# A change to a kernel

A Trainium2 kernel in raw Bass. Each change is traced through the code before it is run; then its result is given, and at the end why.

## The inputs

The reference program's inputs, by name, type and shape:

~~~text
L0_attn_x: float32 [1, 2048, 128]
L0_attn_W_q: float32 [128, 1024]
L0_attn_W_k: float32 [128, 1024]
L0_attn_W_v: float32 [128, 1024]
L0_attn_W_o: float32 [1024, 128]
L0_ffn_router_w: float32 [8, 128]
L0_ffn_expert_bias: float32 [8]
L0_ffn_w1: float32 [8, 256, 128]
L0_ffn_w3: float32 [8, 256, 128]
L0_ffn_w2: float32 [8, 128, 256]
L0_ffn_sw1: float32 [2, 256, 128]
L0_ffn_sw3: float32 [2, 256, 128]
L0_ffn_sw2: float32 [2, 128, 256]
L1_attn_A_log: float32 [128, 16]
L1_attn_W_delta: float32 [128, 128]
L1_attn_W_B: float32 [128, 16]
L1_attn_W_C: float32 [128, 16]
L1_attn_ln_gamma: float32 [128]
L1_attn_ln_beta: float32 [128]
L1_attn_W_ctx: float32 [128, 128]
L1_attn_context_scale: float32 []
L1_attn_W_imp: float32 [128, 128]
L1_ffn_Wr: float32 [128, 8]
L1_ffn_W1: float32 [8, 128, 512]
L1_ffn_b1: float32 [8, 512]
L1_ffn_W2: float32 [8, 512, 128]
L1_ffn_b2: float32 [8, 128]
~~~

## The kernel

This version passes the check below. Parts that the changes do not touch are left out, as marked.

~~~python
from contextlib import ExitStack
import concourse.bass as bass
from concourse import mybir
P = 128
D = 128
T = 2048
NT = T // P
GT = 4
G = GT * P
NG = NT // GT
H, DK = 16, 64
NP = H // 2
E0, NSH, HID = 8, 2, 256
NS = 16
LAG = 3
RS = 4
E1, FF = 8, 512
NF = FF // P
EPS = 1e-5
EULER = 2.718281828459045
ARENA = 20480
F32 = mybir.dt.float32
# ... lines 23 to 25 left out
ALU = mybir.AluOpType
ACT = mybir.ActivationFunctionType
AX = mybir.AxisListType
STAGE1 = ("q0", "q1", "k0", "k1", "v0", "v1", "kt0", "kt1", "a0", "a1", "a2", "a3")
JOBS = ("w0", "w1", "q0", "q1", "b0", "b1", "b2", "b3", "k0", "k1", "wt0", "wt1",
        "v0", "v1", "kt0", "kt1", "o0", "o1", "a0", "a1", "a2", "a3", "y")
RING = 6
def bank_of(job):
    return JOBS.index(job) % RING
def use_of(slot, job, last=NT):
    b = bank_of(job)
    mine = [j for j in JOBS if bank_of(j) == b]
    first = [j for j in mine if j in STAGE1]
    if isinstance(slot, int) and slot == 0:
        return first.index(job) + 1
    if isinstance(slot, int) and slot == last:
        mine_last = [j for j in mine if j not in STAGE1]
        return len(first) + (last - 1) * len(mine) + mine_last.index(job) + 1
    return (slot - 1) * len(mine) + (len(first) + mine.index(job) + 1)
class Steps:
    def __init__(self, eng, sem, base=0):
        self.eng, self.sem, self.base, self.n = eng, sem, base, 0
    def mark(self, ins):
        ins.then_inc(self.sem, 1)
        self.n += 1
    def wait(self):
        self.eng.wait_ge(self.sem, self.base + self.n)
def sandwich(nc, a, out):
    with ExitStack() as ctx:
        def sb(name, shape, dt=F32):
            return ctx.enter_context(nc.sbuf_tensor(name, shape, dt))
        def sem(name):
            return ctx.enter_context(nc.semaphore(name))
        bank = [ctx.enter_context(nc.psum_tensor(f"bank{i}", [P, G], F32)) for i in range(8)]
# ... lines 60 to 63 left out
        neg_half = sb("neg_half", [P, NT])
# ... lines 65 to 68 left out
        xT = sb("xT", [P, T])
# ... lines 70 to 77 left out
        r_val = sb("r_val", [P, GT, D])
# ... lines 79 to 93 left out
        bias = sb("bias", [P, NT, E0])
# ... lines 95 to 101 left out
        W_delta = sb("W_delta", [P, D])
        W_BC3 = sb("W_BC3", [P, 96])
# ... lines 104 to 109 left out
        state = sb("state", [P, NS])
        y_stats = sb("y_stats", [P, GT, 6])
        y_mv = sb("y_mv", [P, GT, 2])
        y_var = sb("y_var", [P, GT])
        y_rstd, y_bias = sb("y_rstd", [P, NG, GT]), sb("y_bias", [P, NG, GT])
        t_rstd, t_bias = sb("t_rstd", [P, NG, GT]), sb("t_bias", [P, NG, GT])
        wait_slot = sb("wait_slot", [P, 1])
        bc = sb("bc", [96, T], BF16)
        bc_mid = sb("bc_mid", [96, G], BF16)
        Wr = sb("Wr", [P, E1])
        b1s = sb("b1s", [P, 2, NF])
        b2s = sb("b2s", [1, 2 * D])
        pooled = sb("pooled", [P, 2])
        pool_part = sb("pool_part", [P, NG])
        lg = sb("lg", [1, 8])
        top8 = sb("top8", [1, 8])
        idx8 = sb("idx8", [1, 8], U32)
        dif = sb("dif", [1, 4])
        wrow = sb("wrow", [1, 2])
        wts = sb("wts", [P, 2])
        attention_only = ExitStack()
        arena = attention_only.enter_context(nc.sbuf_tensor("arena", [P, ARENA], F32))
        at = [0]
        def part(n):
            at[0] += n
            assert at[0] <= ARENA
            return arena[:, at[0] - n:at[0]]
# ... lines 137 to 150 left out
        def mx(name, shape, dt=F32):
            return mixture_only.enter_context(nc.sbuf_tensor(name, shape, dt))
# ... lines 153 to 161 left out
        arena = sb("arena_late", [P, ARENA])
        at[0] = 0
        delta, dx, y_T = [part(T) for _ in range(3)]
        drive = part(RS * G).rearrange("p (b t) -> p b t", b=RS)
        c_sb = part(RS * G).rearrange("p (b t) -> p b t", b=RS)
        hs = part(RS * G).rearrange("p (b t) -> p b t", b=RS)
        hc = part(RS * G).rearrange("p (b t) -> p b t", b=RS)
        at[0] -= RS * G
        soft = part(T)
        bc_rest = hs[0:96, 0, :]
        y_n, z_T, ctx_v = [arena[:, i * 2 * G:(i + 1) * 2 * G].rearrange("p (b t) -> p b t", b=2)
                           for i in range(3)]
        B_bank = (0, 1, 6, 7)
        delta_g = part(G)
        at[0] = 0
        w1s = part(2 * FF).rearrange("p (k f) -> p k f", k=2)
        w2s = part(2 * FF).rearrange("p (k d) -> p k d", k=2)
        w2w = part(2 * FF).rearrange("p (v d) -> p v d", v=2 * NF)
        hg = [part(G) for _ in range(2 * NF)]
# ... lines 181 to 187 left out
        ssm_in = sem("ssm_in")
# ... lines 189 to 193 left out
        xn_ready = sem("xn_ready")
        xT_filled = sem("xT_filled")
        xT_ready = sem("xT_ready")
# ... lines 197 to 216 left out
        ab_filled = sem("ab_filled")
        sil_ready = sem("sil_ready")
        hid_ready = sem("hid_ready")
        ye_filled = sem("ye_filled")
        acc_done = sem("acc_done")
        moe_step = sem("moe_step")
        expA_ready = sem("expA_ready")
        negA_ready = sem("negA_ready")
        zbc_filled = sem("zbc_filled")
        z_step = sem("z_step")
        zlog_ready = sem("zlog_ready")
        delta_ready = sem("delta_ready")
        dx_ready = sem("dx_ready")
        delta_copied = sem("delta_copied")
        head_step = sem("head_step")
        bc_ready = sem("bc_ready")
        B_filled, C_filled = sem("B_filled"), sem("C_filled")
        C_copied_out = sem("C_copied_out")
        decay_ready = sem("decay_ready")
# ... lines 236 to 278 left out
        def _(sp):
            def load_x(g):
                sp.dma_start(x[:, GT * g:GT * g + GT, :], x_dram[:, GT * g:GT * g + GT, :]).then_inc(x_in[g], 16)
# ... lines 282 to 290 left out
            sp.dma_start(routerT[:], a["routerT"]).then_inc(moe_in, 16)
            sp.dma_start(bias[:], a["bias"]).then_inc(moe_in, 16)
            sp.dma_start(rank[:], a["rank"]).then_inc(moe_in, 16)
            sp.dma_start(w1T[:, 0:E0], a["w1T"]).then_inc(moe_in, 16)
# ... lines 295 to 298 left out
            sp.dma_start(w2T[:, E0:], a["sw2T"]).then_inc(moe_in, 16)
            sp.dma_start(select[:], a["select"]).then_inc(ssm_in, 16)
            sp.dma_start(W_delta[:], a["W_delta"]).then_inc(ssm_in, 16)
            for c in range(3):
                sp.dma_start(W_BC3[:, 32 * c:32 * c + NS], a["W_B"]).then_inc(ssm_in, 16)
                sp.dma_start(W_BC3[:, 32 * c + NS:32 * c + 32], a["W_C"]).then_inc(ssm_in, 16)
            sp.dma_start(W_ctx[:], a["W_ctx"]).then_inc(ssm_in, 16)
            sp.dma_start(expA[:], a["A_log"]).then_inc(ssm_in, 16)
            sp.dma_start(gamma[:], a["gamma"]).then_inc(ssm_in, 16)
            sp.dma_start(beta[:], a["beta"]).then_inc(ssm_in, 16)
            sp.dma_start(ctx_scale[:], a["ctx_scale"]).then_inc(ssm_in, 16)
            sp.dma_start(Wr[:], a["Wr"]).then_inc(wr_in, 16)
            sp.wait_ge(idx_ready, 1)
# ... lines 312 to 341 left out
            def result_rstd(n, cols):
                pool.wait_ge(r_var_ready, n + 1)
                pool.tensor_tensor(r_rstd[:, 0:cols], r_var[:, 0:cols], neg_half[:, 0:cols],
                                   ALU.pow).then_inc(r_rstd_ready, 1)
            def next_rstd(n, cols):
                pool.wait_ge(m_var_ready, n + 1)
                pool.tensor_tensor(m_rstd[:, 0:cols], m_var[:, 0:cols], neg_half[:, 0:cols],
                                   ALU.pow).then_inc(m_rstd_ready, 1)
# ... lines 350 to 352 left out
            def lower_part(e):
                pool.wait_ge(w_hi_ready, e + 1)
                for full, hi, lo in ((w1T, w1_hi, w1_lo), (w3T, w3_hi, w3_lo)):
                    ins = pool.tensor_tensor(lo[:, e, :], full[:, e, :], hi[:, e, :].bitcast(F32), ALU.subtract)
                ins.then_inc(w_split_ready, 1)
# ... lines 358 to 369 left out
            def state_group(g):
                for n in range(NS):
                    step = g * NS + n
                    pool.wait_ge(scan_done, step + 1)
                    pool.tensor_tensor(state[:, n:n + 1], hs[:, n % RS, G - 1:G], ones[:, 0:1],
                                       ALU.mult).then_inc(state_saved, 1)
                    pool.wait_ge(C_copied_out, step + 1)
                    if not (isinstance(step, int) and step < RS):
                        pool.wait_ge(yacc_done, step - (RS - 1))
                    pool.tensor_tensor(hc[:, n % RS, :], hs[:, n % RS, :], c_sb[:, n % RS, :],
                                       ALU.mult).then_inc(hc_done, 1)
# ... lines 381 to 398 left out
        def _(pe):
            def input_transposes(layer, groups, after=None):
                for g in groups:
                    n = NG * layer + g
                    if layer == 0:
                        pe.wait_ge(xn_ready, g + 1)
                    else:
                        pe.wait_ge(xn_row_ready, GT * (g + 1))
                    if n >= 2:
                        pe.wait_ge(xT_ready, n - 1)
                    for k in range(GT):
                        last = pe.transpose(bank[6 + g % 2][:, k * P:(k + 1) * P], xn[:, GT * g + k, :], ident[:])
                    last.then_inc(xT_filled, 1)
                    if after and g:
                        after(g - 1)
                if after:
                    after(NG - 1)
# ... lines 416 to 419 left out
                def bank_free(job):
                    n = use_of(s, job)
                    if not (isinstance(n, int) and n == 1):
                        pe.wait_ge(drained[bank_of(job)], n - 1)
                def copied(slot, job):
                    pe.wait_ge(drained[bank_of(job)], use_of(slot, job))
                def done(job, ins):
                    ins.then_inc(filled[bank_of(job)], 1)
# ... lines 428 to 453 left out
                def state_update(target, keys, values, sem_done):
                    for p in range(NP):
                        for r in range(2):
                            h = 2 * p + r
                            ins = pe.matmul(target[DK * r:DK * r + DK, p * DK:(p + 1) * DK],
                                            keys[:, h * DK:(h + 1) * DK], values[:, h * DK:(h + 1) * DK],
                                            start=(not inter and p == 0), stop=True, skip_group_check=True)
                    ins.then_inc(sem_done, 1)
                def projection(job, w_sb):
                    bank_free(job)
                    for i in range(4):
                        p = 4 * int(job[-1]) + i
                        ins = pe.matmul(bank[bank_of(job)][:, i * P:(i + 1) * P], w_sb[:, p * P:(p + 1) * P],
                                        xt[now], start=True, stop=True)
                    done(job, ins)
                def wide_projection(job, w_hi, w_lo):
                    bank_free(job)
                    b = bank[bank_of(job)]
                    cols = slice(G * int(job[-1]), G * int(job[-1]) + G)
                    pe.matmul(b[:], xt_hi[:], w_hi[:, cols], start=True, stop=False)
                    pe.matmul(b[:], xt_hi[:], w_lo[:, cols], start=False, stop=False)
                    done(job, pe.matmul(b[:], xt_lo[:], w_hi[:, cols], start=False, stop=True))
                def scores(job, keys, queries):
                    for i in range(2):
                        p = 2 * int(job[-1]) + i
                        ins = pe.matmul(bank[bank_of(job)][:, i * 2 * P:(i + 1) * 2 * P], keys[:, p * P:(p + 1) * P],
                                        queries[:, p, :, :].rearrange("p r t -> p (r t)"), start=True, stop=True)
                    done(job, ins)
                def turn(job, src):
                    for i in range(4):
                        p = 4 * int(job[-1]) + i
                        ins = pe.transpose(bank[bank_of(job)][:, i * P:(i + 1) * P], src[:, p * P:(p + 1) * P], ident[:])
                    done(job, ins)
# ... lines 487 to 576 left out
                    attention_slot(i * 2 + (2 + u), u)
            attention_slot(NT, 0, last=True)
            def logits(g):
                pe.wait_ge(xT_ready, NG + g + 1)
                for t in range(GT * g, GT * g + GT):
                    ins = pe.matmul(bank[5][:, t * E0:(t + 1) * E0], xT[:, t * P:(t + 1) * P], routerT[:],
                                    start=True, stop=True)
                ins.then_inc(logit_filled, 1)
            pe.wait_ge(moe_in, 16 * 9)
            input_transposes(1, range(NG), logits)
            def expert_out(g, e):
                j = min(e, E0)
                b = bank[4 + j % 2]
                pe.wait_ge(hid_ready, g * 20 + (2 * e + 2))
                if isinstance(g, int) and g == 0 and e == 1:
                    pe.wait_ge(route_step, 1)
                if e <= E0 and not (isinstance(g, int) and g == 0 and j < 2):
                    pe.wait_ge(acc_done, g * (E0 + 1) + (j if j == 0 else j - 1))
                for k in range(GT):
                    for m in range(2):
                        ins = pe.matmul(b[:, k * P:(k + 1) * P], hid[:, e % 2, m, k * P:(k + 1) * P],
                                        w2T[:, e, m, :], start=(k == 0 and m == 0 and e <= E0), stop=(m == 1),
                                        skip_group_check=True)
                ins.then_inc(ye_filled, 1)
            def next_transposes(n):
                pe.wait_ge(xn_ready, n + (1 - NG))
                for k in range(GT):
                    ins = pe.transpose(bank[6][:, k * P:(k + 1) * P], xn[:, k, :], ident[:])
                ins.then_inc(xT_filled, 1)
            def expert_group(g):
                first = isinstance(g, int)
                for e in range(E0 + NSH):
                    for m in range(2):
                        if not (first and e == 0):
                            pe.wait_ge(hid_ready, g * 20 + (2 * e + m - 1))
                        elif m == 0:
                            pe.wait_ge(x_split_ready, 1)
                        if first and m == 0:
                            pe.wait_ge(w_split_ready, e + 1)
                        if m == 0 and not first:
                            pe.wait_ge(x_split_ready, NG)
                        part_m = slice(m * P, (m + 1) * P)
                        x_hi, x_lo = xT_hi[:, bass.ds(g * G, G)], xT_lo[:, bass.ds(g * G, G)]
                        for b, w_hi, w_lo in ((2 * m, w1_hi, w1_lo), (2 * m + 1, w3_hi, w3_lo)):
                            pe.matmul(bank[b][:], w_hi[:, e, part_m], x_hi, start=True, stop=False)
                            pe.matmul(bank[b][:], w_hi[:, e, part_m], x_lo, start=False, stop=False)
                            ins = pe.matmul(bank[b][:], w_lo[:, e, part_m], x_hi, start=False, stop=True)
                        ins.then_inc(ab_filled, 1)
                    if e:
                        expert_out(g, e - 1)
                    elif not first:
                        expert_out(g - 1, E0 + NSH - 1)
                    if e == 7 and not first:
                        next_transposes(g + (2 * NG - 1))
            expert_group(0)
            with pe.Fori(1, NG) as g:
                expert_group(g)
            expert_out(NG - 1, E0 + NSH - 1)
            next_transposes(3 * NG - 1)
            pe.wait_ge(ssm_in, 16 * 13)
            pe.wait_ge(acc_done, NG * (E0 + 1))
            for g in range(NG):
                pe.wait_ge(xT_ready, 2 * NG + g + 1 if g < 2 else 3 * NG)
                pe.matmul(bank[g][0:96, :], W_BC3[:], xT[:, g * G:(g + 1) * G], start=True, stop=True)
                pe.matmul(bank[4 + g][:], W_delta[:], xT[:, g * G:(g + 1) * G], start=True,
                          stop=True).then_inc(zbc_filled, 1)
            def y_sum(g, n):
                pe.wait_ge(hc_done, g * NS + (n + 1))
                if n == 0 and not isinstance(g, int):
                    pe.wait_ge(yT_ready, g)
                pe.matmul(bank[5][:], ident[:], hc[:, n % RS, :], start=(n == 0), stop=(n == NS - 1),
                          skip_group_check=True).then_inc(yacc_done, 1)
            def state_group(g):
                first = isinstance(g, int)
                for n in range(NS):
                    step = g * NS + n
                    if not (first and n < RS):
                        pe.wait_ge(drive_done, step - (RS - 1))
                    elif n == 0:
                        pe.wait_ge(bc_ready, NG)
                        pe.wait_ge(delta_ready, NG)
                    pe.matmul(bank[B_bank[n % RS]][:], select[:, n, :], bc[:, bass.ds(g * G, G)], start=True,
                              stop=True).then_inc(B_filled, 1)
                    if not (first and n == 0):
                        pe.wait_ge(C_copied_out, step)
                    pe.matmul(bank[2][:], select[:, NS + n, :], bc[:, bass.ds(g * G, G)], start=True,
                              stop=True).then_inc(C_filled, 1)
                    if n >= LAG:
                        y_sum(g, n - LAG)
                    elif not first:
                        y_sum(g - 1, NS - LAG + n)
# ... lines 668 to 672 left out
            def tail_in(g):
                pe.wait_ge(yT_ready, g + 1)
                if g >= 2:
                    pe.wait_ge(yn_ready, g - 1)
                for k in range(GT):
                    ins = pe.transpose(bank[g % 2][:, k * P:(k + 1) * P], y_T[:, g * G + k * P:g * G + (k + 1) * P],
                                       ident[:])
                ins.then_inc(ytok_filled, 1)
            tail_in(0)
            tail_in(1)
            for i in range(NG + 2):
# ... lines 684 to 693 left out
                if i >= 2:
                    o = i - 2
                    pe.wait_ge(xn_ready, 2 * NG + o + 1)
                    if o >= 2:
                        pe.wait_ge(xT_ready, 3 * NG + o - 1)
                    for k in range(GT):
                        ins = pe.transpose(bank[4 + o % 2][:, k * P:(k + 1) * P], xn[:, GT * o + k, :], ident[:])
# ... lines 701 to 718 left out
                def out_part(v):
                    pe.wait_ge(w2w_ready, v // NF + 1)
                    pe.wait_ge(gelu_done, g * (2 * NF) + (v + 4) + 1)
                    if v == 0:
                        pe.wait_ge(fv_ready, g + 1)
                    for k in range(GT):
                        ins = pe.matmul(bank[4][:, k * P:(k + 1) * P], hg[v][:, k * P:(k + 1) * P], w2w[:, v, :],
                                        start=(v == 0 and k == 0), stop=(v == 2 * NF - 1), skip_group_check=True)
                    ins.then_inc(yv_done, 1)
# ... lines 728 to 741 left out
        def _(act):
            def input_copies(layer, groups):
                for g in groups:
                    act.wait_ge(xT_filled, NG * layer + g + 1)
                    act.activation(xT[:, g * G:(g + 1) * G], bank[6 + g % 2][:], ACT.Copy).then_inc(xT_ready, 1)
            input_copies(0, [0])
            def tile_input(s, odd):
                act.wait_ge(xT_ready, 1 if isinstance(s, int) and s < GT else NG)
                act.activation(xt[odd], xT[:, s * P:(s + 1) * P] if isinstance(s, int) else xT[:, bass.ds(s * P, P)],
                               ACT.Copy).then_inc(xt_ready, 1)
            def attention_slot(s, odd, first=False, last=False):
                now = odd
                def copy(job, dst):
                    act.wait_ge(filled[bank_of(job)], use_of(s, job))
                    act.activation(dst, bank[bank_of(job)][:], ACT.Copy).then_inc(drained[bank_of(job)], 1)
                def copy_padded(job):
                    act.wait_ge(filled[bank_of(job)], use_of(s, job))
                    p = slice(4 * int(job[-1]), 4 * int(job[-1]) + 4)
                    act.activation(q_T[now][:, p.start * P:p.stop * P], bank[bank_of(job)][:], ACT.Copy)
                    for r in range(2):
                        half = slice(DK * r, DK * r + DK)
                        ins = act.activation(q_pad[now][half, p, r, :],
                                             bank[bank_of(job)][half, :].rearrange("p (n t) -> p n t", n=4), ACT.Copy)
                    ins.then_inc(drained[bank_of(job)], 1)
# ... lines 766 to 797 left out
            input_copies(1, range(NG))
            def next_copy(g):
                act.wait_ge(xT_filled, g + (2 * NG + 1))
                act.activation(wait_slot[:], neg_half[:, 0:1], ACT.Copy)
                dst = xT[:, g * G:(g + 1) * G] if isinstance(g, int) else xT[:, bass.ds(g * G, G)]
                act.activation(dst, bank[6][:], ACT.Copy).then_inc(xT_ready, 1)
            def expert_group(g):
                for e in range(E0 + NSH):
                    for m in range(2):
                        act.wait_ge(ab_filled, g * 20 + (2 * e + m + 1))
                        if not (isinstance(g, int) and e == 0):
                            act.wait_ge(hid_ready, g * 20 + (2 * e + m - 1))
                        act.activation(sil[:, m, :], bank[2 * m][:], ACT.Silu).then_inc(sil_ready, 1)
                    if e == 8 and not isinstance(g, int):
                        next_copy(g - 1)
            expert_group(0)
            with act.Fori(1, NG) as g:
                expert_group(g)
            next_copy(NG - 1)
            act.wait_ge(ssm_in, 16 * 13)
            act.activation(expA[:], expA[:], ACT.Exp).then_inc(expA_ready, 1)
            act.wait_ge(negA_ready, 1)
            for g in range(NG):
                act.wait_ge(zbc_filled, g + 1)
                act.activation(soft[:, g * G:(g + 1) * G], bank[4 + g][:], ACT.Abs).then_inc(z_step, 1)
            for g in range(NG):
                act.wait_ge(z_step, g + 1)
                act.activation(soft[:, g * G:(g + 1) * G], soft[:, g * G:(g + 1) * G], ACT.Exp,
                               scale=-1.0).then_inc(z_step, 1)
            for g in range(NG):
                act.wait_ge(z_step, NG + g + 1)
                act.activation(soft[:, g * G:(g + 1) * G], soft[:, g * G:(g + 1) * G], ACT.Ln,
                               bias=1.0).then_inc(zlog_ready, 1)
            def y_copy(g):
                act.wait_ge(yacc_done, g * NS + NS)
                act.activation(wait_slot[:], neg_half[:, 0:1], ACT.Copy)
                dst = y_T[:, g * G:(g + 1) * G] if isinstance(g, int) else y_T[:, bass.ds(g * G, G)]
                act.activation(dst, bank[5][:], ACT.Copy).then_inc(yT_ready, 1)
            act.wait_ge(delta_ready, NG)
            def state_group(g):
                first = isinstance(g, int)
                for n in range(NS):
                    step = g * NS + n
                    if n == 0:
                        if not first:
                            act.wait_ge(decay_ready, g * NS)
                            act.activation(wait_slot[:], neg_half[:, 0:1], ACT.Copy)
                        act.activation(delta_g, delta[:, bass.ds(g * G, G)], ACT.Copy).then_inc(delta_copied, 1)
                        act.wait_ge(delta_copied, g + 1)
                    act.wait_ge(C_filled, step + 1)
                    if not (first and n < RS):
                        act.wait_ge(hc_done, step - (RS - 1))
                    act.activation(c_sb[:, n % RS, :], bank[2][:], ACT.Copy).then_inc(C_copied_out, 1)
                    if not (first and n < 2):
                        act.wait_ge(scan_done, step - 1)
                    act.activation(bank[3 + n % 2][:], delta_g, ACT.Exp,
                                   scale=negA[:, n:n + 1]).then_inc(decay_ready, 1)
                    if n == LAG and not first:
                        y_copy(g - 1)
# ... lines 857 to 859 left out
            y_copy(NG - 1)
            def normed(dst, src, scale, bias):
                for k in range(GT):
                    ins = act.activation(dst(k), src(k), ACT.Identity, scale=scale[:, k:k + 1], bias=bias[:, k:k + 1])
                return ins
            for i in range(NG + 3):
                if 1 <= i <= NG:
# ... lines 867 to 870 left out
                    act.activation(ctx_v[:, o % 2, :], bank[6 + o % 2][:], ACT.Copy,
                                   scale=ctx_scale[:, 0:1]).then_inc(ctx_drained, 1)
                if i < NG:
                    act.wait_ge(y_bias_ready, i + 1)
# ... lines 875 to 882 left out
                if i < NG:
# ... lines 884 to 886 left out
                    act.activation(z_T[:, i % 2, :], bank[2 + i % 2][:], ACT.Identity, scale=gamma[:, 0:1],
                                   bias=beta[:, 0:1]).then_inc(zT_ready, 1)
                if i >= 3:
                    o = i - 3
                    act.wait_ge(xT_filled, 3 * NG + o + 1)
                    act.activation(xT[:, o * G:(o + 1) * G], bank[4 + o % 2][:], ACT.Copy,
                                   accum_out=pool_part[:, o:o + 1]).then_inc(xT_ready, 1)
            act.wait_ge(b1_in, 32)
            with act.Fori(0, NG) as g:
                for v in range(2 * NF):
                    act.wait_ge(hf_filled, g * (2 * NF) + (v + 1))
                    act.wait_ge(yv_done, g * (2 * NF) + v + 1)
                    act.activation(hg[v], bank[v % 4][:], ACT.Gelu,
                                   bias=b1s[:, v // NF, v % NF:v % NF + 1]).then_inc(gelu_done, 1)
        @block.vector
        def _(dve):
            n_steps = Steps(dve, n_step)
            def normalise(g):
                dve.wait_ge(n_rstd_ready, g + 1)
                for k in range(GT):
                    t = GT * g + k
                    ins = dve.tensor_scalar(xn[:, t, :], x[:, t, :], n_mv[:, t, 0:1], n_rstd[:, t:t + 1],
                                            ALU.subtract, ALU.mult)
                ins.then_inc(xn_ready, 1)
            def weight_split(w, hi, lo, done):
                kv_steps.mark(dve.tensor_copy(hi[:], w[:]))
                kv_steps.wait()
                dve.tensor_tensor(lo[:], w[:], hi[:].bitcast(F32), ALU.subtract).then_inc(done, 1)
            def tile_split(t):
                cols = xT[:, t * P:(t + 1) * P] if isinstance(t, int) else xT[:, bass.ds(t * P, P)]
                dve.tensor_copy(xt_hi[:], cols).then_inc(xt_step, 1)
                dve.wait_ge(xt_step, t + 1)
                dve.tensor_tensor(xt_lo[:], cols, xt_hi[:].bitcast(F32), ALU.subtract).then_inc(xt_split_ready, 1)
# ... lines 920 to 942 left out
            def row_stats(steps, srcs, stats, mv, var, var_ready):
                k_all = len(srcs)
                for k, src in enumerate(srcs):
                    ins = dve.bn_stats(stats[:, k, :], src)
                steps.mark(ins)
                steps.wait()
                dve.memset(var[:, 0:k_all], 0.0)
                for k in range(k_all):
                    ins = dve.bn_aggr(mv[:, k, :], stats[:, k, :])
                steps.mark(ins)
                steps.wait()
                dve.tensor_scalar(var[:, 0:k_all], mv[:, 0:k_all, 1], EPS, None, ALU.add).then_inc(var_ready, 1)
            def scaled(dsts, srcs, mv, rstd):
                for k, (dst, src) in enumerate(zip(dsts, srcs)):
                    ins = dve.tensor_scalar(dst, src, mv[:, k, 0:1], rstd[:, k:k + 1], ALU.subtract, ALU.mult)
                return ins
            def result_stats(steps, srcs):
                row_stats(steps, srcs, r_stats, r_mv, r_var, r_var_ready)
            def next_stats(steps, cols):
                row_stats(steps, [r_new[:, k, :] for k in range(cols)], m_stats, m_mv, m_var, m_var_ready)
# ... lines 963 to 965 left out
                def masked(job, dst):
                    dve.wait_ge(filled[bank_of(job)], use_of(s, job))
                    dve.tensor_tensor(dst, bank[bank_of(job)][:], mask[:], ALU.mult)\
                       .then_inc(drained[bank_of(job)], 1)
                def state_copy(dst, src):
                    for r in range(2):
                        half = slice(DK * r, DK * r + DK)
                        ins = dve.tensor_copy(dst[half, :, half], src[half, :].rearrange("p (n c) -> p n c", n=NP))
                    return ins
# ... lines 975 to 1016 left out
            def upper_parts(e):
                for hi, full in ((w1_hi, w1T), (w3_hi, w3T)):
                    ins = dve.tensor_copy(hi[:, e, :], full[:, e, :])
                ins.then_inc(w_hi_ready, 1)
            def split_x(g):
                cols = slice(g * G, (g + 1) * G)
                x_steps.mark(dve.tensor_copy(xT_hi[:, cols], xT[:, cols]))
                x_steps.wait()
                dve.tensor_tensor(xT_lo[:, cols], xT[:, cols], xT_hi[:, cols].bitcast(F32), ALU.subtract)\
                   .then_inc(x_split_ready, 1)
            x_steps = Steps(dve, x_split_step)
            dve.wait_ge(xT_ready, 2 * NG)
            route = Steps(dve, route_step)
            def step(ins):
                route.mark(ins)
                route.wait()
            def wide(v):
                return v.unsqueeze(2).to_broadcast([P, NT, E0])
            def route_choice(c):
# ... lines 1036 to 1047 left out
                else:
                    dve.tensor_tensor(gate[:, 0, :], top[:, 1, :], top[:, 0, :], ALU.subtract).then_inc(gate_dif, 1)
            def route_weights():
                dve.wait_ge(gate_exp, 1)
                step(dve.tensor_scalar(gate[:, 2, :], gate[:, 1, :], 1.0, None, ALU.add))
                step(dve.reciprocal(gate[:, 2, :], gate[:, 2, :]))
                step(dve.tensor_tensor(gate[:, 3, :], gate[:, 1, :], gate[:, 2, :], ALU.mult))
                step(dve.tensor_tensor(pick[:, 0], pick[:, 0], wide(gate[:, 2, :]), ALU.mult))
                step(dve.tensor_tensor(pick[:, 1], pick[:, 1], wide(gate[:, 3, :]), ALU.mult))
                step(dve.tensor_tensor(combine[:], pick[:, 0], pick[:, 1], ALU.add))
            def new_rows(steps, g, srcs, n_result):
                rows = x[:, g * GT:(g + 1) * GT, :] if isinstance(g, int) else x[:, bass.ds(g * GT, GT), :]
                dve.wait_ge(r_rstd_ready, n_result)
                steps.mark(scaled([r_val[:, k, :] for k in range(GT)], srcs, r_mv, r_rstd))
                steps.wait()
                steps.mark(dve.tensor_tensor(r_new[:], rows, r_val[:], ALU.add))
                steps.wait()
                return dve.tensor_scalar(rows, r_new[:], 1.0, None, ALU.mult)
            moe_rows = [moe_out[:, k, :] for k in range(GT)]
            def add_expert(g, e):
# ... lines 1068 to 1070 left out
                if not (isinstance(g, int) and g == 0 and e == 0):
                    dve.wait_ge(acc_done, g * (E0 + 1) + j)
                if e < E0:
                    for k in range(GT):
# ... lines 1075 to 1080 left out
                else:
                    ins = dve.tensor_tensor(moe_out[:], b[:].rearrange("p (k d) -> p k d", k=GT), acc[:], ALU.add)
                ins.then_inc(acc_done, 1)
            def next_xn(g):
                dve.wait_ge(m_rstd_ready, g + (NT + 1))
                if not isinstance(g, int):
                    dve.wait_ge(xT_filled, g + 2 * NG)
                scaled([xn[:, k, :] for k in range(GT)], [r_new[:, k, :] for k in range(GT)], m_mv, m_rstd)\
                    .then_inc(xn_ready, 1)
            def expert_group(g):
                first = isinstance(g, int)
                steps = None if first else Steps(dve, moe_step, (g - 1) * 6)
                for e in range(E0 + NSH):
                    for m in range(2):
                        dve.wait_ge(sil_ready, g * 20 + (2 * e + m + 1))
                        if not (first and e < 2):
                            dve.wait_ge(ye_filled, g * 10 + e - 1)
                        dve.tensor_tensor(hid[:, e % 2, m, :], bank[2 * m + 1][:], sil[:, m, :], ALU.mult)\
                           .then_inc(hid_ready, 1)
                    if first:
                        if e + 2 < E0 + NSH:
                            upper_parts(e + 2)
                        if e < 2:
                            route_choice(e)
                        elif e == 2:
                            route_weights()
                            add_expert(g, 0)
                        if 4 <= e < 4 + NG - 1:
                            split_x(e - 3)
                    if 1 <= e <= E0 and not (first and e == 1):
                        add_expert(g, e - 1)
                    if not first:
                        if e == 0:
                            add_expert(g - 1, E0 + NSH - 1)
                        elif e == 1:
                            dve.wait_ge(acc_done, g * (E0 + 1))
                            result_stats(steps, moe_rows)
                        elif e == 2:
                            new_rows(steps, g - 1, moe_rows, g + NT)
                        elif e == 4:
                            next_stats(steps, GT)
                        elif e == 5:
                            next_xn(g - 1)
            upper_parts(0)
            upper_parts(1)
            split_x(0)
            expert_group(0)
            with dve.Fori(1, NG) as g:
                expert_group(g)
            last_steps = Steps(dve, moe_step, (NG - 1) * 6)
            add_expert(NG - 1, E0 + NSH - 1)
            dve.wait_ge(acc_done, NG * (E0 + 1))
            result_stats(last_steps, moe_rows)
            new_rows(last_steps, NG - 1, moe_rows, NT + NG)
            next_stats(last_steps, GT)
            dve.wait_ge(xT_filled, 3 * NG - 1)
            next_xn(NG - 1)
            dve.wait_ge(expA_ready, 1)
            dve.tensor_scalar(negA[:], expA[:], -1.0, None, ALU.mult).then_inc(negA_ready, 1)
            head = Steps(dve, head_step)
            for g in range(NG):
                cols = slice(g * G, (g + 1) * G)
                dve.wait_ge(zbc_filled, g + 1)
                head.mark(dve.tensor_copy(bc[:, cols], bank[g][0:96, :]))
                head.wait()
                head.mark(dve.tensor_tensor(bc_rest, bank[g][0:96, :], bc[:, cols], ALU.subtract))
                head.wait()
                head.mark(dve.tensor_copy(bc_mid[:], bc_rest))
                head.wait()
                dve.tensor_copy(bc[32:64, cols], bc_mid[32:64, :])
                dve.tensor_tensor(bc[64:96, cols], bc_rest[64:96, :], bc_mid[64:96, :],
                                  ALU.subtract).then_inc(bc_ready, 1)
            for g in range(NG):
                cols = slice(g * G, (g + 1) * G)
                dve.wait_ge(zlog_ready, g + 1)
                dve.scalar_tensor_tensor(out=delta[:, cols], in0=bank[4 + g][:], scalar=0.0, in1=soft[:, cols],
                                         op0=ALU.max, op1=ALU.add).then_inc(delta_ready, 1)
            dve.wait_ge(state_zeroed, 1)
            def state_group(g):
                first = isinstance(g, int)
                def drive_n(n):
                    if n == 0:
                        dve.wait_ge(dx_ready, g + 1)
                    dve.wait_ge(B_filled, g * NS + (n + 1))
                    if not (first and n < RS):
                        dve.wait_ge(scan_done, g * NS + n - (RS - 1))
                    dve.tensor_tensor(drive[:, n % RS, :], dx[:, bass.ds(g * G, G)], bank[B_bank[n % RS]][:],
                                      ALU.mult).then_inc(drive_done, 1)
                drive_n(0)
                for n in range(NS):
                    step = g * NS + n
                    if n + 1 < NS:
                        drive_n(n + 1)
                    dve.wait_ge(decay_ready, step + 1)
                    dve.wait_ge(drive_done, step + 1)
                    if not (first and n < RS):
                        dve.wait_ge(state_saved, step - (RS - 1))
                        dve.wait_ge(hc_done, step - (RS - 1))
                    dve.tensor_tensor_scan(hs[:, n % RS, :], bank[3 + n % 2][:], drive[:, n % RS, :],
                                           state[:, n:n + 1], ALU.mult, ALU.add).then_inc(scan_done, 1)
            state_group(0)
            with dve.Fori(1, NG) as g:
                state_group(g)
            tail = Steps(dve, tail_step)
            def ctx_rows(g):
                return [ctx_v[:, g % 2, k * P:(k + 1) * P] for k in range(GT)]
            def y_rows(g):
                return [bank[g % 2][:, k * P:(k + 1) * P] for k in range(GT)]
            def bias_of(out, mv, rstd):
                return dve.scalar_tensor_tensor(out=out, in0=mv[:, :, 0], scalar=-1.0, in1=rstd,
                                                op0=ALU.mult, op1=ALU.mult)
            for i in range(NG + 2):
# ... lines 1193 to 1195 left out
                if i >= 2:
# ... lines 1197 to 1202 left out
                    tail.mark(dve.tensor_tensor(rows, rows, r_val[:], ALU.add))
                    tail.wait()
                    row_stats(tail, [rows[:, k, :] for k in range(GT)], m_stats, m_mv, m_var, m_var_ready)
                if i < NG:
# ... lines 1207 to 1211 left out
                if 1 <= i <= NG:
                    dve.wait_ge(ctx_drained, i)
                    result_stats(tail, ctx_rows(i - 1))
            dve.wait_ge(xT_ready, 4 * NG)
            pick_steps = Steps(dve, pick_step)
            def pick_do(ins):
                pick_steps.mark(ins)
                pick_steps.wait()
            pick_do(dve.tensor_reduce(pooled[:, 0:1], pool_part[:], AX.X, ALU.add))
            dve.tensor_scalar(pooled[:, 1:2], pooled[:, 0:1], 1.0 / T, None, ALU.mult).then_inc(pooled_ready, 1)
# ... lines 1222 to 1224 left out
            dve.max_index(idx8[:], top8[:], lg[:]).then_inc(idx_ready, 1)
            dve.tensor_tensor(dif[:, 0:1], top8[:, 1:2], top8[:, 0:1], ALU.subtract).then_inc(dif_ready, 1)
            dve.wait_ge(dexp_ready, 1)
            pick_do(dve.tensor_scalar(dif[:, 2:3], dif[:, 1:2], 1.0, None, ALU.add))
# ... lines 1229 to 1231 left out
            for g in range(NG):
                cols = slice(g * G, (g + 1) * G)
                xf_steps.mark(dve.tensor_copy(xT_hi[:, cols], xT[:, cols]))
                xf_steps.wait()
                dve.tensor_tensor(xT_lo[:, cols], xT[:, cols], xT_hi[:, cols].bitcast(F32), ALU.subtract)\
                   .then_inc(xf_split_ready, 1)
            w1s_steps = Steps(dve, w1s_step)
            for k in range(2):
                dve.wait_ge(w1_in[k], 16)
                w1s_steps.mark(dve.tensor_copy(w1s_hi[:, k, :], w1s[:, k, :]))
                w1s_steps.wait()
                dve.tensor_tensor(w1s_lo[:, k, :], w1s[:, k, :], w1s_hi[:, k, :].bitcast(F32), ALU.subtract)\
                   .then_inc(w1s_split_ready, 1)
# ... lines 1245 to 1271 left out
def kernel(**inputs):
# ... lines 1273 to 1282 left out
    arrays = {
        "x": i["L0_attn_x"].reshape(T, D),
        "ident": np.eye(P, dtype=np.float32),
        "mask": np.tile(later, (1, GT)),
# ... lines 1287 to 1306 left out
    aps = {k[:-5]: nc.dram_tensor(k, v.shape, mybir.dt.from_np(v.dtype), kind="ExternalInput").ap()
           for k, v in arrays.items()}
    out = nc.dram_tensor("out_dram", (1, T, D), F32, kind="ExternalOutput").ap()
# ... lines 1310 to 1313 left out
~~~

## The check

Each version is built for the chip and then run in the instruction-level simulator with its race detector on. The run must end, and the outputs must be finite and agree with the reference within bounds. A version can fail by a data race, a semaphore race, a deadlock, NaN or inf, wrong values, a read of memory that it has not written, or a refusal by the build. The simulator fills memory that was never written with NaN and refuses most reads of bytes that still belong to an earlier tile.

## Change 1, to the kernel above

~~~diff
--- before.py
+++ after.py
@@ -116,6 +116,9 @@
         wait_slot = sb("wait_slot", [P, 1])
         bc = sb("bc", [96, T], BF16)
         bc_mid = sb("bc_mid", [96, G], BF16)
+        bc_rest = r_val[0:96].rearrange("p k d -> p (k d)")
+        z_all = sb("z_all", [P, (NG - 1) * G])
+        wait_slot_v = sb("wait_slot_v", [P, 2])
         Wr = sb("Wr", [P, E1])
         b1s = sb("b1s", [P, 2, NF])
         b2s = sb("b2s", [1, 2 * D])
@@ -168,7 +171,6 @@
         hc = part(RS * G).rearrange("p (b t) -> p b t", b=RS)
         at[0] -= RS * G
         soft = part(T)
-        bc_rest = hs[0:96, 0, :]
         y_n, z_T, ctx_v = [arena[:, i * 2 * G:(i + 1) * 2 * G].rearrange("p (b t) -> p b t", b=2)
                            for i in range(3)]
         B_bank = (0, 1, 6, 7)
@@ -223,6 +225,7 @@
         expA_ready = sem("expA_ready")
         negA_ready = sem("negA_ready")
         zbc_filled = sem("zbc_filled")
+        z_copied = sem("z_copied")
         z_step = sem("z_step")
         zlog_ready = sem("zlog_ready")
         delta_ready = sem("delta_ready")
@@ -583,6 +586,7 @@
                                     start=True, stop=True)
                 ins.then_inc(logit_filled, 1)
             pe.wait_ge(moe_in, 16 * 9)
+            pe.wait_ge(ssm_in, 16 * 13)
             input_transposes(1, range(NG), logits)
             def expert_out(g, e):
                 j = min(e, E0)
@@ -603,6 +607,11 @@
                 for k in range(GT):
                     ins = pe.transpose(bank[6][:, k * P:(k + 1) * P], xn[:, k, :], ident[:])
                 ins.then_inc(xT_filled, 1)
+            def state_projections(g):
+                pe.wait_ge(xT_ready, g + (2 * NG + 1))
+                cols = xT[:, g * G:(g + 1) * G] if isinstance(g, int) else xT[:, bass.ds(g * G, G)]
+                pe.matmul(bank[7][0:96, :], W_BC3[:], cols, start=True, stop=True)
+                pe.matmul(bank[6][:], W_delta[:], cols, start=True, stop=True).then_inc(zbc_filled, 1)
             def expert_group(g):
                 first = isinstance(g, int)
                 for e in range(E0 + NSH):
@@ -626,20 +635,17 @@
                         expert_out(g, e - 1)
                     elif not first:
                         expert_out(g - 1, E0 + NSH - 1)
-                    if e == 7 and not first:
+                    if e == 6 and not first:
                         next_transposes(g + (2 * NG - 1))
+                    if e == 8 and not first:
+                        state_projections(g - 1)
             expert_group(0)
             with pe.Fori(1, NG) as g:
                 expert_group(g)
             expert_out(NG - 1, E0 + NSH - 1)
+            pe.wait_ge(z_copied, NG - 1)
             next_transposes(3 * NG - 1)
-            pe.wait_ge(ssm_in, 16 * 13)
-            pe.wait_ge(acc_done, NG * (E0 + 1))
-            for g in range(NG):
-                pe.wait_ge(xT_ready, 2 * NG + g + 1 if g < 2 else 3 * NG)
-                pe.matmul(bank[g][0:96, :], W_BC3[:], xT[:, g * G:(g + 1) * G], start=True, stop=True)
-                pe.matmul(bank[4 + g][:], W_delta[:], xT[:, g * G:(g + 1) * G], start=True,
-                          stop=True).then_inc(zbc_filled, 1)
+            state_projections(NG - 1)
             def y_sum(g, n):
                 pe.wait_ge(hc_done, g * NS + (n + 1))
                 if n == 0 and not isinstance(g, int):
@@ -808,26 +814,35 @@
                         if not (isinstance(g, int) and e == 0):
                             act.wait_ge(hid_ready, g * 20 + (2 * e + m - 1))
                         act.activation(sil[:, m, :], bank[2 * m][:], ACT.Silu).then_inc(sil_ready, 1)
-                    if e == 8 and not isinstance(g, int):
+                    if e == 7 and not isinstance(g, int):
                         next_copy(g - 1)
+                    if e == 9 and not isinstance(g, int):
+                        act.wait_ge(zbc_filled, g)
+                        act.activation(wait_slot[:], neg_half[:, 0:1], ACT.Copy)
+                        act.activation(z_all[:, bass.ds((g - 1) * G, G)], bank[6][:], ACT.Copy).then_inc(z_copied, 1)
             expert_group(0)
             with act.Fori(1, NG) as g:
                 expert_group(g)
-            next_copy(NG - 1)
+            def softplus_terms(groups, source):
+                for g in groups:
+                    act.activation(soft[:, g * G:(g + 1) * G], source(g), ACT.Abs).then_inc(z_step, 1)
+                base = 2 * groups[0]
+                for n, g in enumerate(groups):
+                    act.wait_ge(z_step, base + n + 1)
+                    act.activation(soft[:, g * G:(g + 1) * G], soft[:, g * G:(g + 1) * G], ACT.Exp,
+                                   scale=-1.0).then_inc(z_step, 1)
+                for n, g in enumerate(groups):
+                    act.wait_ge(z_step, base + len(groups) + n + 1)
+                    act.activation(soft[:, g * G:(g + 1) * G], soft[:, g * G:(g + 1) * G], ACT.Ln,
+                                   bias=1.0).then_inc(zlog_ready, 1)
             act.wait_ge(ssm_in, 16 * 13)
             act.activation(expA[:], expA[:], ACT.Exp).then_inc(expA_ready, 1)
+            act.wait_ge(z_copied, NG - 1)
+            softplus_terms(range(NG - 1), lambda g: z_all[:, g * G:(g + 1) * G])
+            next_copy(NG - 1)
+            act.wait_ge(zbc_filled, NG)
+            softplus_terms([NG - 1], lambda g: bank[6][:])
             act.wait_ge(negA_ready, 1)
-            for g in range(NG):
-                act.wait_ge(zbc_filled, g + 1)
-                act.activation(soft[:, g * G:(g + 1) * G], bank[4 + g][:], ACT.Abs).then_inc(z_step, 1)
-            for g in range(NG):
-                act.wait_ge(z_step, g + 1)
-                act.activation(soft[:, g * G:(g + 1) * G], soft[:, g * G:(g + 1) * G], ACT.Exp,
-                               scale=-1.0).then_inc(z_step, 1)
-            for g in range(NG):
-                act.wait_ge(z_step, NG + g + 1)
-                act.activation(soft[:, g * G:(g + 1) * G], soft[:, g * G:(g + 1) * G], ACT.Ln,
-                               bias=1.0).then_inc(zlog_ready, 1)
             def y_copy(g):
                 act.wait_ge(yacc_done, g * NS + NS)
                 act.activation(wait_slot[:], neg_half[:, 0:1], ACT.Copy)
@@ -1087,6 +1102,26 @@
                     dve.wait_ge(xT_filled, g + 2 * NG)
                 scaled([xn[:, k, :] for k in range(GT)], [r_new[:, k, :] for k in range(GT)], m_mv, m_rstd)\
                     .then_inc(xn_ready, 1)
+            def split_bc(g):
+                cols = slice(g * G, (g + 1) * G) if isinstance(g, int) else bass.ds(g * G, G)
+                head = Steps(dve, head_step, g * 3)
+                dve.wait_ge(zbc_filled, g + 1)
+                dve.memset(wait_slot_v[:, 0:1], 0.0)
+                head.mark(dve.tensor_copy(bc[:, cols], bank[7][0:96, :]))
+                head.wait()
+                head.mark(dve.tensor_tensor(bc_rest, bank[7][0:96, :], bc[:, cols], ALU.subtract))
+                head.wait()
+                head.mark(dve.tensor_copy(bc_mid[:], bc_rest))
+                head.wait()
+                dve.memset(wait_slot_v[:, 1:2], 0.0)
+                dve.tensor_copy(bc[32:64, cols], bc_mid[32:64, :])
+                dve.tensor_tensor(bc[64:96, cols], bc_rest[64:96, :], bc_mid[64:96, :],
+                                  ALU.subtract).then_inc(bc_ready, 1)
+            def delta_of(g, z):
+                cols = slice(g * G, (g + 1) * G)
+                dve.wait_ge(zlog_ready, g + 1)
+                dve.scalar_tensor_tensor(out=delta[:, cols], in0=z, scalar=0.0, in1=soft[:, cols],
+                                         op0=ALU.max, op1=ALU.add).then_inc(delta_ready, 1)
             def expert_group(g):
                 first = isinstance(g, int)
                 steps = None if first else Steps(dve, moe_step, (g - 1) * 6)
@@ -1121,6 +1156,8 @@
                             next_stats(steps, GT)
                         elif e == 5:
                             next_xn(g - 1)
+                        elif e == 9:
+                            split_bc(g - 1)
             upper_parts(0)
             upper_parts(1)
             split_x(0)
@@ -1137,24 +1174,10 @@
             next_xn(NG - 1)
             dve.wait_ge(expA_ready, 1)
             dve.tensor_scalar(negA[:], expA[:], -1.0, None, ALU.mult).then_inc(negA_ready, 1)
-            head = Steps(dve, head_step)
-            for g in range(NG):
-                cols = slice(g * G, (g + 1) * G)
-                dve.wait_ge(zbc_filled, g + 1)
-                head.mark(dve.tensor_copy(bc[:, cols], bank[g][0:96, :]))
-                head.wait()
-                head.mark(dve.tensor_tensor(bc_rest, bank[g][0:96, :], bc[:, cols], ALU.subtract))
-                head.wait()
-                head.mark(dve.tensor_copy(bc_mid[:], bc_rest))
-                head.wait()
-                dve.tensor_copy(bc[32:64, cols], bc_mid[32:64, :])
-                dve.tensor_tensor(bc[64:96, cols], bc_rest[64:96, :], bc_mid[64:96, :],
-                                  ALU.subtract).then_inc(bc_ready, 1)
-            for g in range(NG):
-                cols = slice(g * G, (g + 1) * G)
-                dve.wait_ge(zlog_ready, g + 1)
-                dve.scalar_tensor_tensor(out=delta[:, cols], in0=bank[4 + g][:], scalar=0.0, in1=soft[:, cols],
-                                         op0=ALU.max, op1=ALU.add).then_inc(delta_ready, 1)
+            for g in range(NG - 1):
+                delta_of(g, z_all[:, g * G:(g + 1) * G])
+            split_bc(NG - 1)
+            delta_of(NG - 1, bank[6][:])
             dve.wait_ge(state_zeroed, 1)
             def state_group(g):
                 first = isinstance(g, int)
~~~

### Trace

1. Hunks in order.
 - Allocation: `bc_rest` becomes a view of `r_val[0:96]`. New are `z_all` [128, 1536] F32 (6144 bytes per partition) and `wait_slot_v` [128, 2]. The `hs` alias of `bc_rest` goes.
 - Semaphore `z_copied` is added.
 - PE: the `ssm_in` wait moves before the layer 1 transposes. `state_projections` is added (banks 7 and 6). `next_transposes` moves from e == 7 to e == 6, and the projections run at e == 8. The tail gains `wait_ge(z_copied, NG - 1)` and loses the `acc_done` wait and the projection loop on banks 0 to 7.
 - ACT: `next_copy` moves to e == 7, and a bank 6 copy into `z_all` comes at e == 9. `softplus_terms` runs for groups 0 to 2, then `next_copy(3)`, then group 3.
 - DVE: `split_bc` runs at e == 9 and once after the loop. `delta_of` replaces the delta loop.

2. Is `ssm_in` 208 reachable at the earlier PE wait? The increments are select, W_delta, six W_BC3 pieces, W_ctx, expA, gamma, beta and ctx_scale, which make 13, or 208. They come before SP's `wait_ge(idx_ready, 1)`. SP lines 282 to 290 and 295 to 298 are not printed. The loads just ahead feed `moe_in`, which PE already awaited at this point. Nothing printed blocks the load.

3. Counters of the layer 2 input, for loop trip g.
 - `next_transposes(g + 7)` waits `xn_ready >= g + 4`: 5, 6, 7. DVE's `next_xn(g - 1)` at e == 5 supplies exactly those. Its own wait, `xT_filled >= g + 7`, is 8 at g = 1 (from layers 0 and 1) and 9 at g = 2 (from trip 1).
 - ACT `next_copy(g - 1)` waits `xT_filled >= g + 8`. PE gives that at e == 6, before the e == 7 matmuls that ACT needs first. `xT_ready` then becomes 9, 10, 11.
 - `state_projections(g - 1)` waits `xT_ready >= g + 8`, the same numbers.
 - After the loop: `xn_ready` 8, `xT_filled` 12 and `xT_ready` 12 all match.

4. Can the engines lock? At e == 6 PE has already given `ab_filled` for e == 6, and DVE reaches e == 5 without anything later from PE. At e == 8 PE needs ACT's e == 7 copy, and ACT needs only transposes already issued. ACT and DVE at e == 9 need `zbc_filled >= g`, issued at e == 8 before the e == 9 matmuls. No cycle appears in the loop.

5. Bank 6 has four uses per trip: transposes, `next_copy`, projection, z copy. The projection waits on `xT_ready`, so the copy has been read. Does the next trip's transpose overwrite an unread z? At g = 2, e == 6, m == 1, PE waits `hid_ready >= 52`. That is DVE's product for e == 5, which needs `sil_ready` 52. ACT issued that Silu after the z copy of trip 1, and ACT is strict FIFO, so its completion signal follows the copy. After the loop, `pe.wait_ge(z_copied, NG - 1)` says it directly: 3 copies, value 3.

6. Bank 7: `split_bc(g - 2)` reads it at the end of trip g - 1. PE at e == 8, m == 1 waits `hid_ready >= g*20 + 16`, whose DVE product was issued after that read. `split_bc` itself waits on its head steps after both bank reads. First use: layer 1's copies ended with `xT_ready` 8, and the wait is 9. Final group: `xn_ready` 8 comes from `next_xn(3)`, behind `split_bc(2)`. Readers of banks 6 and 7 are on different banks, so they do not collide.

7. `head_step`: the base is 3*(g - 1) in the loop, giving bases 0, 3, 6. The last call has base 9. Three marks each reach 3, 6, 9, 12, with no gap. `bc_ready` reaches 4, as PE's state group requires.

8. `bc_rest` in `r_val`: `new_rows` at e == 2 writes and reads all of `r_val`, with `steps.wait()` after the reading add. `split_bc` writes at e == 9, long after that. The next `new_rows` writes `r_val` after `result_stats` waits for later DVE completions, which covers the last unmarked subtraction too. Last trip: `new_rows(last_steps, 3, ...)` comes before `split_bc(3)`, and the tail uses `r_val` only later. Shape: 96 partitions by 4*128 = 512, equal to bank 7's slice. Operands of the part copies start at partitions 32 or 64 on both sides.

9. `z_step`: the first call has three Abs (1 to 3), Exp waits 1, 2, 3 and raises it to 6, and Ln waits 4, 5, 6. The second call has base 6: Abs gives 7, Exp waits 7 and gives 8, and Ln waits 6 + 1 + 0 + 1 = 8. `zlog_ready` reaches 3, then 4. DVE takes groups 0 to 2, then `split_bc(3)`, then `delta_of(3, bank[6])` after `zlog_ready` 4. ACT's `negA_ready` wait is now after softplus, and DVE gives it without needing softplus. No circular wait.

10. Removed waits. `acc_done` at 36 protected banks 4 and 5 from the old projections, and the new ones use neither. In the state phase PE waits `bc_ready` 4 and `delta_ready` 4, and ACT waits `delta_ready` 4. Both follow DVE's last `add_expert`, and `delta_ready` 4 follows every read of banks 6 and 7. Banks 3, 4 and 5 are therefore free.

11. A second role of the removed waits: `soft` lies in `arena_late`, at floats 12288 to 14336 (bytes 49152 to 57344), in space that may also have held `mixture_only` tensors. ACT now writes it after only `z_copied` 3 and its own last Silu (`ab_filled` 80). Then DVE may still be reading `sil`, and PE and DVE may still use `hid`, `acc` and `moe_out`. Are those at these bytes? Expert weights and `xT_hi`/`xT_lo` would be harmless, since ACT's wait for `ab_filled` 80 covers their last PE reads in this phase. The allocation lines 153 to 161 are left out, so the overlap cannot be established. It stays an open risk.

12. `delta` (bytes 0 to 8192) is written by DVE after its own last `add_expert`, which follows the last `expert_out`. Whatever mixture data was there is finished with on PE, and on ACT through `zlog_ready`. `z_all` and `bc` sit outside the arena, so loop writes are safe. All 1536 columns of `z_all` are written (0, 512, 1024) before softplus reads them behind `z_copied` 3.

13. Operands: PE reads SBUF and writes one bank per matmul. ACT and DVE read PSUM with at most one PSUM tensor. `z_all` adds 6 KiB, and the total cannot be formed from the printed lines.

14. Weighing: every counter matches on the first, middle and last trips, and each bank reuse has an ordering. The riskiest printed access is the transpose into bank 6 over the z copy, closed by the `hid_ready` chain in the loop and by `pe.wait_ge(z_copied, NG - 1)` after it. The remaining doubt is the early write of `soft` over possible mixture storage, which would be a data race, then space. The forecast is a pass with moderate confidence.

Verdict before the run: it passes the check (chance of passing: 60 in 100).

### Result

The version passed the check.

## Why change 1 passed

A near version failed with a data race:

~~~text
PsumBankConflict: PSUM bank conflict (core 0): PE WRITE(bank6) and the earlier Activation READ(bank6) both use PSUM bank 6, partitions 0-31, and nothing orders them: the earlier instruction is Activation instruction #404 and engine PE is only synchronized with Activation instructions through #402.
Prior Instruction I-2871 : ACT Activation out=[dt.float32@z_all_set:R[Activation_tmp_2869][[1536, 128], [1, 512]]] in=[dt.float32@bank6_set:[[512, 128], [1, 512]], 0, 1, 0] func=ActivationFunctionType.Copy  update:S[z_copied]++1
[cut]
~~~

From that version to this one:

~~~diff
--- before.py
+++ after.py
@@ -644,4 +644,5 @@
                 expert_group(g)
             expert_out(NG - 1, E0 + NSH - 1)
+            pe.wait_ge(z_copied, NG - 1)
             next_transposes(3 * NG - 1)
             state_projections(NG - 1)
~~~

The easiest place to break is bank 6 after the expert loop. In the last trip, g = 3, ACT issues its final Silu. It then issues the `wait_slot` copy and the read of `bank[6]` into `z_all`, which increments `z_copied`. PE next runs `expert_out(NG - 1, E0 + NSH - 1)`, whose wait is `hid_ready` 80. That value needs `sil_ready` 80, so it proves only the final Silu, issued before the z copy. The wait in `next_transposes`, `xn_ready` 8, comes from DVE work that never waits on `z_copied`. Only `pe.wait_ge(z_copied, NG - 1)` orders the transposes into bank 6 behind the third copy.

The near version lacks exactly that line. Its message names the earlier Activation read with output `z_all_set` and `update:S[z_copied]++1` against a PE write of bank 6. It puts that read at #404, while PE is synchronized only through #402, likely the final Silu.

Inside the loop the line is not needed. The transposes at e == 6 follow a `hid_ready` wait on Silus that ACT issued after the previous trip's copy.

The deciding rule is the message's: two engines on one PSUM bank and quadrant need an ordering. The Trainium skill's PSUM page says that such an overlap on the chip raises `PSUM_COLLISION`.

The trace in hindsight. The forecast was right. Step 5 decided it. It recounted the in-loop chain (`hid_ready` 52 from e == 5, behind a Silu issued after the z copy) and closed the tail with `pe.wait_ge(z_copied, NG - 1)`, value 3. It did not spell out why `hid_ready` 80 and `xn_ready` 8 would fail to order the last copy; the near version's run shows that.

One sentence of step 11 is too wide: ACT's wait for `ab_filled` 80 covers PE's last reads of the w1 and w3 parts and of `xT_hi`/`xT_lo`, but not of `w2T`, which `expert_out` reads after that increment. Step 11 rested on left-out allocation lines and stayed a doubt; the pass shows that the simulator found no unordered overlap with `soft`. Step 13's uncounted space is settled too, since the build accepted it. Step 2's unseen SP lines block nothing.

To carry over. When a PSUM evacuation moves to the end of a loop body, check the code after the loop separately: in-loop waits may cover the copy only on the next trip, so the last copy needs its own wait before the bank is rewritten, unless something else after the loop already orders it.
